# A change to a kernel

A Trainium2 kernel in Tile for eight cores. Each change is traced through the code before it is run; then its result is given, and at the end why.

## The reference

~~~python
import numpy as np
import jax
import jax.numpy as jnp
def _softmax(x, axis=-1):
    return jax.nn.softmax(x, axis=axis)
def _gelu(x):
    return jax.nn.gelu(x, approximate=True)
def _silu(x):
    return jax.nn.silu(x)
def _sigmoid(x):
    return jax.nn.sigmoid(x)
def _layernorm(x, axis=-1, eps=1e-05):
    m = jnp.mean(x, axis=axis, keepdims=True)
    v = jnp.var(x, axis=axis, keepdims=True)
    return (x - m) / jnp.sqrt(v + eps)
def _scatter_add(tgt, idx, src, axis=0):
    return tgt.at[idx].add(src)
def _segment_sum(src, seg, n):
    return jax.ops.segment_sum(src, seg, n)
kernel_name = 'mk_seq_postln_d1_jaxref_r4_a902ff'
def setup_float32(seed: int=0):
    np.random.seed(seed)
    _w = jnp.asarray
    def _L0_attn_setup():
        import jax, jax.numpy as jnp
        import numpy as np
        DIM = 256
        N_HEADS = 16
        HEAD_DIM = DIM // N_HEADS
        SCALE = HEAD_DIM ** (-0.5)
        key = jax.random.key(0)
        k1, k2, k3 = jax.random.split(key, 3)
        x = jax.random.normal(k1, (4, 512, DIM), dtype=jnp.float32)
        w_qkv = jax.random.normal(k2, (DIM, 3 * DIM), dtype=jnp.float32) * DIM ** (-0.5)
        w_proj = jax.random.normal(k3, (DIM, DIM), dtype=jnp.float32) * DIM ** (-0.5)
        b_proj = jnp.zeros((DIM,), dtype=jnp.float32)
        return {'x': x, 'w_qkv': w_qkv, 'w_proj': w_proj, 'b_proj': b_proj}
    _L0_attn_in = _L0_attn_setup()
    def _L0_ffn_setup():
        import jax, jax.numpy as jnp
        import numpy as np
        B, C, D = (2, 512, 256)
        I = 512
        E, K = (8, 2)
        CF = 1.25
        key = jax.random.key(0)
        k1, k2, k3, k4 = jax.random.split(key, 4)
        scale = 0.02
        return {'hidden_states': jax.random.normal(k1, (B, C, D), jnp.float32), 'Wg': jax.random.normal(k2, (E, D), jnp.float32) * scale, 'W1': jax.random.normal(k3, (E, D, 2 * I), jnp.float32) * scale, 'W2': jax.random.normal(k4, (E, I, D), jnp.float32) * scale}
    _L0_ffn_in = _L0_ffn_setup()
    _d = {'L0_attn_x': _L0_attn_in['x'], 'L0_attn_w_qkv': _L0_attn_in['w_qkv'], 'L0_attn_w_proj': _L0_attn_in['w_proj'], 'L0_attn_b_proj': _L0_attn_in['b_proj'], 'L0_ffn_Wg': _L0_ffn_in['Wg'], 'L0_ffn_W1': _L0_ffn_in['W1'], 'L0_ffn_W2': _L0_ffn_in['W2']}
    _x0 = _d['L0_attn_x']
    _d['L0_attn_x'] = jax.random.normal(jax.random.fold_in(jax.random.key(0), 1), (32, 512, 256), dtype=_x0.dtype)
    del _x0
    return _d
def reference_float32(L0_attn_x, L0_attn_w_qkv, L0_attn_w_proj, L0_attn_b_proj, L0_ffn_Wg, L0_ffn_W1, L0_ffn_W2):
    def _L0_attn_ref(x, w_qkv, w_proj, b_proj):
        import jax, jax.numpy as jnp
        import numpy as np
        DIM = 256
        N_HEADS = 16
        HEAD_DIM = DIM // N_HEADS
        SCALE = HEAD_DIM ** (-0.5)
        b, s, d = x.shape
        qkv = (x @ w_qkv).reshape(b, s, 3, N_HEADS, HEAD_DIM)
        q, k, v = jnp.moveaxis(qkv, 2, 0)
        scores = jnp.einsum('bqhd,bkhd->bhqk', q, k) * SCALE
        attn = jax.nn.softmax(scores, axis=-1)
        out = jnp.einsum('bhqk,bkhd->bqhd', attn, v).reshape(b, s, d)
        return out @ w_proj + b_proj
    def _L0_ffn_ref(hidden_states, Wg, W1, W2):
        import jax, jax.numpy as jnp
        import numpy as np
        B, C, D = (2, 512, 256)
        I = 512
        E, K = (8, 2)
        CF = 1.25
        Bx, Cx, d = hidden_states.shape
        N = Bx * Cx
        cap = int(N * K * CF / E)
        x = hidden_states.reshape(N, d)
        logits = x @ Wg.T
        top_v, top_i = jax.lax.top_k(logits, K)
        gates = jax.nn.softmax(top_v, axis=-1)
        flat_e = top_i.reshape(N * K)
        gates_f = gates.reshape(N * K)
        tok = jnp.repeat(jnp.arange(N), K)
        onehot = jax.nn.one_hot(flat_e, E, dtype=jnp.int32)
        pos = jnp.cumsum(onehot, axis=0) - 1
        pos_f = jnp.take_along_axis(pos, flat_e[:, None], axis=1)[:, 0]
        keep = pos_f < cap
        pos_safe = jnp.where(keep, pos_f, cap)
        exp_batches = jnp.zeros((E, cap, d), x.dtype).at[flat_e, pos_safe].set(x[tok], mode='drop')
        h = jnp.einsum('ecd,edf->ecf', exp_batches, W1)
        inp, gate = jnp.split(h, 2, axis=-1)
        h = jax.nn.gelu(inp, approximate=False) * gate
        exp_out = jnp.einsum('eci,eid->ecd', h, W2)
        gathered = exp_out[flat_e, jnp.minimum(pos_safe, cap - 1)]
        contrib = jnp.where(keep, gates_f, 0.0)[:, None] * gathered
        out = jax.ops.segment_sum(contrib, tok, num_segments=N)
        return out.reshape(Bx, Cx, d)
    x = L0_attn_x
    x = _layernorm(x + _L0_attn_ref(x, L0_attn_w_qkv, L0_attn_w_proj, L0_attn_b_proj), axis=-1)
    x = _layernorm(x + _L0_ffn_ref(x, L0_ffn_Wg, L0_ffn_W1, L0_ffn_W2), axis=-1)
    return x
_drawn_inputs = setup_float32
def setup_float32(seed=0):
    import zlib
    import numpy as np
    out = dict(_drawn_inputs(seed))
    spreads = {'L0_attn_b_proj': (0.0, 0.1)}
    factors = {'L0_ffn_Wg': 3.652, 'L0_ffn_W1': 3.188, 'L0_ffn_W2': 3.181}
    for name, (base, spread) in spreads.items():
        noise = np.random.default_rng([zlib.crc32(name.encode()), seed]).standard_normal(out[name].shape)
        drawn = base * np.exp(spread * noise) if base else spread * noise
        out[name] = jnp.asarray(drawn.astype(out[name].dtype))
    for name, factor in factors.items():
        out[name] = (out[name] * factor).astype(out[name].dtype)
    return out
def setup_inputs():
    return {k: jnp.asarray(v).astype(jnp.bfloat16) for k, v in setup_float32(0).items()}
def reference(**inputs):
    out = reference_float32(**{k: v.astype(jnp.float32) for k, v in inputs.items()})
    return jax.tree.map(lambda v: v.astype(jnp.bfloat16), out)
~~~

## The kernel

This version passes the check below. Parts that the changes do not touch are left out, as marked.

~~~python
from concourse import mybir, bass
from concourse.bass import IndirectOffsetOnAxis
from concourse.ap import dram_disjoint_views
from concourse.libnrt import PhysicalAddress
from concourse.replica_groups import get_dma_mask_from_physical, logical_to_physical_core_id
BF = mybir.dt.bfloat16
F32 = mybir.dt.float32
I32 = mybir.dt.int32
U32 = mybir.dt.uint32
AF = mybir.ActivationFunctionType
ALU = mybir.AluOpType
AX = mybir.AxisListType
ET = mybir.EngineType
EPS = 1e-5
NB = 4
NT = 16
NU = 2
UB = NB // NU
UT = NT // NU
R = 512 * UB
R1 = R + 128
NJ = 2 * UT + 7
# ... lines 23 to 29 stand in the diff
WHY = "the value is clamped or a count where it is made"
def input_shard_spec():
    return {"L0_attn_x": (("core_a", "core_b", "hbm"), None, None)}
def kernel(tc, ins, outs):
    nc = tc.nc
    x_d = ins["L0_attn_x"]
    wqkv_d = ins["L0_attn_w_qkv"]
    wp_d = ins["L0_attn_w_proj"]
    bp_d = ins["L0_attn_b_proj"]
    wg_d = ins["L0_ffn_Wg"]
    w1_d = ins["L0_ffn_W1"]
    w2_d = ins["L0_ffn_W2"]
    out = outs[0]
    from contextlib import ExitStack
    st = ExitStack()
    cp = st.enter_context(tc.sbuf_pool(name="const", bufs=1))
    ps = st.enter_context(tc.tile_pool(name="ps", bufs=1, space=bass.MemoryType.PSUM))
    dr = st.enter_context(tc.tile_pool(name="dr", bufs=1, space=bass.MemoryType.DRAM))
    def pm(shape, dt=F32):
        return ps.tile(shape, dt, tag="m", bufs=3, name="m")
    V, G, S, P = nc.vector, nc.gpsimd, nc.scalar, nc.tensor
    def rsqrt(out_, var, n, pool):
        hv = pool.tile([128, n], F32, name="hv", bufs=2)
        V.tensor_scalar(hv[:], var, EPS, None, op0=ALU.add)
        sh = pool.tile([128, n], I32, name="sh", bufs=2)
        V.tensor_scalar(sh[:], hv[:].bitcast(I32), 1, None, op0=ALU.arith_shift_right)
        V.tensor_scalar(hv[:], hv[:], -0.5, None, op0=ALU.mult)
        y = pool.tile([128, n], F32, name="yn", bufs=2)
        V.tensor_scalar(y[:].bitcast(I32), sh[:], -1.0, 1597463007.0, op0=ALU.mult, op1=ALU.add)
        yield
        for i in range(3):
            t = pool.tile([128, n], F32, name="tn", bufs=2)
            V.tensor_tensor(t[:], y[:], y[:], op=ALU.mult)
            V.tensor_tensor(t[:], t[:], hv[:], op=ALU.mult)
            V.scalar_tensor_tensor(y[:] if i < 2 else out_, t[:], 1.5, y[:], op0=ALU.add, op1=ALU.mult)
            yield
    x_sb = [cp.tile([128, 4, 256], BF, name=f"x_sb{b}") for b in range(NB)]
# ... lines 67 to 69 left out
    wq_raw = cp.tile([128, 2, 768], BF, name="wq_raw")
    nc.scalar.dma_start(out=wq_raw[:], in_=wqkv_d.rearrange("(c p) f -> p c f", p=128))
    for b in range(1, NB):
        load_x(b)
    wp_pad = cp.tile([128, 4, 264], BF, name="wp_pad")
    G.memset(wp_pad[:], 0.0)
    wp_v = wp_d.rearrange("(m q a p r) d -> p q r m a d", m=2, q=2, a=2, p=2)
    wg_raw = cp.tile([8, 256], BF, name="wg_raw")
    brow = cp.tile([1, 8], BF, name="brow")
    bias = cp.tile([128, 256], BF, name="bias")
    bT = cp.tile([128, 2], BF, name="bT")
# ... lines 81 to 84 left out
    nc.scalar.dma_start(out=bias[:], in_=bp_d[:].unsqueeze(0).to_broadcast([128, 256]))
    nc.scalar.dma_start(out=bT[:], in_=bp_d.rearrange("(c p) -> p c", p=128))
    ident = cp.tile([128, 128], BF, name="ident")
    G.memset(ident[:], 0.0)
    G.affine_select(out=ident[:], in_=ident[:], compare_op=ALU.not_equal, fill=1.0, base=0,
                    pattern=[[-1, 128]], channel_multiplier=1)
    hrow = cp.tile([128, 4], F32, name="hrow")
    for a in range(4):
        V.tensor_reduce(hrow[:, a:a + 1], ident[:].rearrange("p (j a r) -> p j a r", a=4, r=16)[:, :, a, :],
                        axis=AX.XY, op=ALU.add)
    v_aug = [cp.tile([128, 4, 16, 32], BF, name=f"v_aug{b}") for b in range(2)]
    for b in range(2):
        G.memset(v_aug[b][:], 1.0)
    upper = cp.tile([128, 128], BF, name="upper")
    G.memset(upper[:], 0.0)
    G.affine_select(out=upper[:], in_=upper[:], compare_op=ALU.is_ge, fill=1.0, base=0,
                    pattern=[[-1, 128]], channel_multiplier=1)
    ones = cp.tile([128, 128], BF, name="ones")
    V.memset(ones[:], 1.0)
    it = cp.tile([128, 8], I32, name="it")
# ... lines 105 to 112 stand in the diff
    V.tensor_copy(jt[:], itj[:])
    itr = cp.tile([128, 8, 8], I32, name="itr")
# ... lines 115 to 125 stand in the diff
    mv = cp.tile([128, NT, 2], F32, name="mv")
    rstd = cp.tile([128, NT], F32, name="rstd")
# ... lines 128 to 136 stand in the diff
    hs = cp.tile([128, JA, 2, 512], BF, name="hs")
    wall = cp.tile([128, 8, 3072], BF, name="wall")
    wallf = wall[:].rearrange("p e f -> p (e f)")
    xs_d = [dr.tile([8 * R1 + 128, 256], BF, name=f"xs_d{u}") for u in range(NU)]
# ... lines 141 to 146 stand in the diff
    def setup_proj():
        for c in range(2):
            t = pm([128, 8], BF)
            P.transpose(t[:], wg_raw[:, 128 * c:128 * c + 128], ident[0:8, 0:8])
            V.tensor_copy(wgT[:, c, :], t[:])
        yield 500
        for g in range(4):
            t = pm([128, 2, 128], BF)
            for c in range(2):
                P.transpose(t[:, c, :], wp_pad[:, g, 128 * c:128 * c + 128], ident[:])
            wpT = ap.tile([128, 2, 128], BF, name="wpT", bufs=2)
            V.tensor_copy(wpT[:], t[:])
            yield 500
            t2 = pm([128, 8])
            for c in range(2):
                P.matmul(t2[:], lhsT=wpT[:, c, :], rhs=wgT[:, c, :], start=c == 0, stop=c == 1)
            V.tensor_copy(wp_pad[:, g, 256:264], t2[:])
        yield 500
        t = pm([1, 8])
        for c in range(2):
            P.matmul(t[:], lhsT=bT[:, c:c + 1], rhs=wgT[:, c, :], start=c == 0, stop=c == 1)
        V.tensor_copy(brow[:], t[:])
# ... lines 169 to 175 stand in the diff
        if len(chain) >= 2:
# ... lines 177 to 185 stand in the diff
            chained(G.dma_start(out=dst, in_=src))
    T = {"guard": False}
    def few(n, g):
        return g if T["guard"] else n
    def prep_items(b):
        def xt():
            xT = ap.tile([128, 2, 512], BF, name="xT", bufs=few(3, 1))
            T["xT", b] = xT
            for c in range(2):
                t = pm([128, 512], BF)
                for k in range(4):
                    P.transpose(t[:, 128 * k:128 * k + 128], x_sb[b][:, k, 128 * c:128 * c + 128], ident[:])
                V.tensor_copy(xT[:, c, :], t[:])
                yield 512
        def v(k):
            xT = T["xT", b]
            t = pm([128, 2, 256])
            for s in range(2):
# ... lines 204 to 216 left out
        def k(m):
# ... lines 218 to 223 left out
            kf = ap.tile([128, 512], BF, name="kf", bufs=few(2, 1))
            V.tensor_copy(kf[:], t[:])
            for a in range(4):
                V.tensor_scalar(T["k", b][:, 4 * m + a, :], kf[:], hrow[:, a:a + 1], None, op0=ALU.mult)
        return dict(x=xt(), q0=q(0), k0=k(0), v0=v(0), v2=v(2), q1=q(1), k1=k(1))
    def prep_order(d):
        return [d[k] for k in ("x", "q0", "k0", "v0", "v2", "q1", "k1")]
# ... lines 231 to 237 left out
    def small(n=1):
        while dq and n > 0:
            try:
                next(dq[0])
# ... lines 242 to 244 left out
    def pump(cols):
        while queue and cols > 0:
            try:
                cols -= next(queue[0])
# ... lines 249 to 252 left out
    def run(*gens):
        for g in gens:
            for _ in g:
                pass
    def prep_guard(b):
        xT = T["xT", b]
        indcol = ap.tile([128, 1], F32, name="indcol")
        V.tensor_reduce(indcol[:], ident[:].rearrange("p (j r) -> p j r", r=32)[:, :, 16], axis=AX.X, op=ALU.add)
        pads = []
        for i in range(2):
            dst = ap.tile([128, 8, 512], BF, name="k", bufs=2)
            for g in range(4):
# ... lines 265 to 276 left out
                else:
                    V.tensor_scalar(dst[:, g, :], t[:], indcol[:], None, op0=ALU.add)
            pads.append(dst)
        qT, kT = pads
        for qt in range(4):
            mx = ap.tile([128, 16], F32, name="mx", bufs=1)
            for h in range(16):
# ... lines 284 to 287 left out
                V.tensor_reduce(mx[:, h:h + 1], t[:], axis=AX.X, op=ALU.max)
            mm = ap.tile([128, 16, 32], BF, name="mm", bufs=1)
            V.memset(mm[:], 0.0)
            V.tensor_scalar(mm[:, :, 16], mx[:], -1.0, None, op0=ALU.mult)
# ... lines 292 to 294 left out
            V.tensor_tensor(qT[:, 0:4, 128 * qt:128 * qt + 128], qT[:, 0:4, 128 * qt:128 * qt + 128], t[:], op=ALU.add)
        T["q", b], T["k", b] = qT, kT
    def attention(b, plan, guard=False):
        pend = None
        def av_step(g, kc, es):
# ... lines 300 to 305 left out
            if kc == 3:
                a = ap.tile([128, 512], F32, name="avs", bufs=few(5, 3))
# ... lines 308 to 312 left out
                last = b == NB - 1 and g >= 2 and not guard
                if last:
                    dq.insert(0, normalise_here(b, g, a))
                if g % 2 == 0:
                    T["a"] = a
                else:
                    normalise(b, g - 1, [T["a"], a], dd, last)
        def normalise(b, g, aa, dd, last):
            dn = den[:, 2 * b + g // 2, :]
            s = {}
            def load():
                nc.sync.dma_start(out=dn, in_=dd[:].rearrange("h (a f) -> (h a) f", f=32))
            def rec():
                r = ap.tile([128, 32], F32, name="rec", bufs=few(3, 1))
                V.reciprocal(r[:], dn)
                s["rd"] = dr.tile([8, 512], F32, name="rd", bufs=3)
                nc.sync.dma_start(out=s["rd"][:].rearrange("h (a f) -> (h a) f", f=32), in_=r[:])
            def back():
                s["rb"] = ap.tile([128, 2, 512], F32, name="rb", bufs=1)
                for j in range(4):
                    nc.sync.dma_start(out=s["rb"][32 * j:32 * j + 32, :, :],
# ... lines 334 to 340 stand in the diff
            if guard:
                for _, f in todo:
                    f()
            else:
                late.extend(todo)
        def normalise_here(b, g, a):
            rf = ap.tile([128, 512], F32, name="rf", bufs=1)
            V.stream_shuffle(rf[:], a[:], [16 + i % 16 for i in range(32)])
            yield
# ... lines 350 to 356 stand in the diff
        steps = [(g, kc) for g in range(4) for kc in range(4)]
        def scores(g, kc, pr):
            if True:
                sc = ps.tile([128, 2, 512], F32, tag="sc", bufs=2, name="sc")
                for jj in range(2):
                    if guard:
                        rows, gq, gk = slice(32 * (2 * pr + jj), 32 * (2 * pr + jj) + 32), g, g
                    else:
                        rows, gq, gk = slice(64 * jj, 64 * jj + 64), g // 2, 2 * g + pr
                    P.matmul(sc[:, jj, :], lhsT=T["k", b][rows, gk, 128 * kc:128 * kc + 128],
                             rhs=T["q", b][rows, gq, :], start=True, stop=True)
                e = ap.tile([128, 2, 512], BF, name="e", bufs=few(6, 4))
                S.activation(e[:], sc[:], AF.Exp, scale=0.25)
            return e
        for s, (g, kc) in enumerate(steps):
            for w in plan.get(s, []):
                if callable(w):
                    w()
                else:
                    queue.append(w)
# ... lines 377 to 386 left out
            if plan.get("drain") == s:
# ... lines 388 to 395 left out
    def tail_items(b, tag=""):
        def residual():
            xb = ap.tile([128, 4, 256], F32, name="xb", bufs=1)
            G.tensor_tensor(xb[:], x_sb[b][:], bias[:].unsqueeze(1).to_broadcast([128, 4, 256]), op=ALU.add)
            T["xb", b] = xb
            yield 0
        def proj(k):
            n = 4 * b + k
            xT = T["xT", b]
            y = pm([128, 264])
            for g in range(4):
                P.matmul(y[:], lhsT=T["oT", b, g][:, 128 * k:128 * k + 128], rhs=wp_pad[:, g, :], start=g == 0, stop=False)
                yield 264
            P.matmul(y[:, 256:264], lhsT=ones[0:1, :], rhs=brow[:], start=False, stop=False)
            for c in range(2):
                P.matmul(y[:, 256:264], lhsT=xT[:, c, 128 * k:128 * k + 128], rhs=wgT[:, c, :], start=False, stop=c == 1)
            yield 100
            z = ap.tile([128, 256], F32, name="z1", bufs=4)
            T["z1", n] = z
            V.tensor_tensor(z[:], y[:, 0:256], T["xb", b][:, k, :], op=ALU.add)
            V.tensor_copy(lraw[:, n, :], y[:, 256:264])
# ... lines 417 to 435 stand in the diff
        return a.unsqueeze(1).to_broadcast([128, n, 8])
    def t8(name, n=4):
        return rp.tile([128, n, 8], F32, name=name, bufs=1)
    def tn(name, n=4):
# ... lines 440 to 495 stand in the diff
        for k in range(2):
# ... lines 497 to 508 stand in the diff
                tc.add_to_no_dep_group(key, i.ins)
        th = tn("th")
        S.activation(th[:], d[:], AF.Tanh, scale=-0.5)
        yield
# ... lines 513 to 521 stand in the diff
        tcum = rp.tile([128, 8], F32, name="tcum", bufs=1)
        V.tensor_tensor_scan(tcum[:], ones[:, 0:8], tf[:], 0.0, op0=ALU.mult, op1=ALU.add)
        yield
        ge = rp.tile([1, NJ, 8], F32, name="ge", bufs=1)
        V.tensor_tensor(ge[:], tcum[0:1, :].unsqueeze(1).to_broadcast([1, NJ, 8]),
                        jt[:].unsqueeze(2).to_broadcast([1, NJ, 8]), op=ALU.is_le)
        ef = rp.tile([1, NJ], F32, name="ef", bufs=1)
        V.tensor_reduce(ef[:], ge[:], axis=AX.X, op=ALU.add)
        yield
        V.tensor_scalar(ef[:], ef[:], 7.0, None, op0=ALU.min)
        V.tensor_scalar(wreg[u][:], ef[:], 3072.0, None, op0=ALU.mult)
        V.scalar_tensor_tensor(ef[:], ge[:, :, 7], 1000.0, ef[:], op0=ALU.mult, op1=ALU.add)
        V.tensor_tensor(ge[:], ge[:], tf[0:1, :].unsqueeze(1).to_broadcast([1, NJ, 8]), op=ALU.mult)
        yield
        bf = rp.tile([1, NJ], F32, name="bf", bufs=1)
        V.tensor_reduce(bf[:], ge[:], axis=AX.X, op=ALU.add)
        V.tensor_tensor(bf[:], jt[:], bf[:], op=ALU.subtract)
        V.tensor_scalar(bf[:], bf[:], 128.0, None, op0=ALU.mult)
        yield
# ... lines 541 to 547 stand in the diff
        n = min(8, NJ - j0)
        return nc.values_load_multi_w_load_instructions(t[0:1, j0:j0 + n], engines=[eng], min_val=0, max_val=hi,
                                                        skip_runtime_bounds_check_because=WHY)[1]
    def moe_regs(u, what):
        pe, sp = [], []
        for j0 in range(0, NJ, 8):
            pe.extend(regs(wreg[u], j0, ET.PE, 7 * 3072))
            if what == "all":
                sp.extend(regs(rreg[u], j0, ET.SP, 8 * R1))
        return pe, sp
    def moe0(u, j, rg):
        xg = rp.tile([128, 256], BF, name="xg", bufs=6)
        nc.sync.dma_start(out=xg[:], in_=xs_d[u][bass.ds(rg[1][j], 128), :])
        T["xg", u, j] = xg
    def moe1a(u, j):
        xg = T["xg", u, j]
        t = pm([128, 2, 128], BF)
        for c in range(2):
            P.transpose(t[:, c, :], xg[:, 128 * c:128 * c + 128], ident[:])
        xgT = rp.tile([128, 2, 128], BF, name="xgT", bufs=4)
        V.tensor_copy(xgT[:], t[:])
        T["xgT", u, j] = xgT
    def moe1b(u, j, rg, direct):
        pe, xgT = rg[0], T["xgT", u, j]
# ... lines 572 to 576 left out
        for i in range(2):
            for c in range(2):
                P.matmul(hh[i], lhsT=xgT[:, c, :], rhs=wallf[:, bass.ds(pe[j] + (c * 1024 + i * 512), 512)],
                         start=c == 0, stop=c == 1)
                yield 512
        if direct:
            gl = rp.tile([128, 512], BF, name="gl", bufs=2)
            S.activation(gl[:], hh[0], AF.Gelu)
            hm = rp.tile([128, 512], BF, name="hm", bufs=3)
            V.tensor_tensor(hm[:], gl[:], hh[1], op=ALU.mult)
# ... lines 587 to 591 left out
    def moe2a(u, j):
# ... lines 593 to 595 left out
        hT = rp.tile([128, 4, 128], BF, name="hT", bufs=3)
        S.copy(hT[:], t[:])
        T["hT", u, j] = hT
    def moe2b(u, j, rg):
        pe, hT = rg[0], T["hT", u, j]
        y = pm([128, 256])
        for c in range(4):
            P.matmul(y[:], lhsT=hT[:, c, :], rhs=wallf[:, bass.ds(pe[j] + (2048 + c * 256), 256)], start=c == 0, stop=c == 3)
        ysb = rp.tile([128, 256], BF, name="ysb", bufs=4)
        S.copy(ysb[:], y[:])
        nc.sync.dma_start(out=yviews[u][j][128 * j:128 * j + 128, :], in_=ysb[:])
    def early(u, rg, n):
        for j in range(n):
            moe0(u, j, rg())
        yield 1 << 20
        yield 1 << 20
        moe1a(u, 0)
        yield 256
        for j in range(n):
            if j + 1 < n:
                moe1a(u, j + 1)
                yield 256
            yield from moe1b(u, j, rg(), False)
    def pipeline(work, rg, at={}, rate=3):
        full = [w for w in work if not w[2]]
        done = [0, 0]
        def ahead(k, n):
            while done[k] < min(n, len(full)):
                u, j, _ = full[done[k]]
                if k == 0:
                    moe0(u, j, rg[u])
# ... lines 627 to 629 left out
        ahead(0, 4)
        ahead(1, 2)
        seen = 0
        for i in range(len(work) + 2):
            for f in at.get(i, []):
                f()
            if i < len(work) and not work[i][2]:
                seen += 1
                ahead(0, seen + 4)
                ahead(1, seen + 1)
                run(moe1b(work[i][0], work[i][1], rg[work[i][0]], True))
            small(1)
            if 1 <= i <= len(work):
                moe2a(*work[i - 1][:2])
            small(1)
            if i >= 2:
                u, j, _ = work[i - 2]
                moe2b(u, j, rg[u])
# ... lines 648 to 654 stand in the diff
    ax = ExitStack()
    ap = ax.enter_context(tc.sbuf_pool(name="ap", bufs=1))
    pr = [prep_items(b) for b in range(NB)]
    rg = {}
    def names(b, *keys):
        return [pr[b][k] for k in keys]
    def front(*gens):
        return lambda: queue.__setitem__(slice(0, 0), list(gens))
    def plan(**kw):
        return {int(k[1:]) if k[0] == "w" else k: v for k, v in kw.items()}
    def settle(b):
        run(*prep_order(pr[b]))
    def rg0():
        need("table", 0)
        rg[0] = moe_regs(0, "all")
    run(*names(0, "x", "q0", "k0"))
# ... lines 671 to 681 stand in the diff
    bad = cp.tile([128, 1], BF, name="bad")
    def in_range():
        b1 = rp.tile([128, 2], F32, name="b1")
        dall = den[:].rearrange("p a f -> p (a f)")
        V.tensor_reduce(b1[:, 0:1], dall, axis=AX.X, op=ALU.max)
        V.tensor_reduce(b1[:, 1:2], dall, axis=AX.X, op=ALU.min)
        yield
        b2 = rp.tile([128, 2], F32, name="b2")
        V.tensor_scalar(b2[:, 0:1], b1[:, 0:1], DEN_HI, None, op0=ALU.is_gt)
        V.tensor_scalar(b2[:, 1:2], b1[:, 1:2], DEN_LO, None, op0=ALU.is_lt)
        V.tensor_tensor(bad[:], b2[:, 0:1], b2[:, 1:2], op=ALU.add)
        yield
        fp = pm([128, 1])
        P.matmul(fp[:], lhsT=ones[:], rhs=bad[:], start=True, stop=True)
        yield
        V.tensor_copy(ctot[:, 8:9], fp[:])
    call = mp.tile([128, 8, 9], F32, name="call")
# ... lines 699 to 705 stand in the diff
            cc.wait_inc(recv, inc, acquire=[call[:]])
        yield
        yield
        yield
# ... lines 710 to 725 stand in the diff
            sf = mp.tile([128, UT], F32, name="gsf", bufs=2)
            V.tensor_reduce(sf[:], w[:], axis=AX.X, op=ALU.add)
            V.tensor_copy(gsl[u, k][:], sf[:])
            yield
# ... lines 730 to 736 stand in the diff
            V.tensor_tensor(w[:], kp[:], oh[k][:, sl, :], op=ALU.mult)
            sf = mp.tile([128, UT], F32, name="gsf", bufs=2)
            V.tensor_reduce(sf[:], w[:], axis=AX.X, op=ALU.add)
            V.tensor_tensor(gt[k][:, sl], gt[k][:, sl], sf[:], op=ALU.mult)
            yield
    fin = mp.tile([128, NT, 256], BF, name="fin")
    def gather(u, n0):
        r = []
        for k in range(2):
            rk = mp.tile([128, 256], BF, name=f"r{k}", bufs=8)
            G.indirect_dma_start(out=rk[:], out_offset=None, in_=ys_d[u][:, :],
                                 in_offset=IndirectOffsetOnAxis(ap=gsl[u, k][:, n0:n0 + 1], axis=0))
            r.append(rk)
        T["r", u, n0] = r
    def combine(u, n0, w=4):
        zs, mv2 = [], mp.tile([128, w, 2], F32, name="mv2", bufs=2)
        for i in range(w):
            n = UT * u + n0 + i
            r = T["r", u, n0 + i]
            z = mp.tile([128, 256], F32, name="z", bufs=6)
            V.scalar_tensor_tensor(z[:], r[0][:], gt[0][:, n:n + 1], x1[:, n, :], op0=ALU.mult, op1=ALU.add)
            V.scalar_tensor_tensor(z[:], r[1][:], gt[1][:, n:n + 1], z[:], op0=ALU.mult, op1=ALU.add)
# ... lines 759 to 762 left out
            zs.append(z)
            yield
        rr2 = mp.tile([128, w], F32, name="rr2", bufs=2)
        yield from rsqrt(rr2[:], mv2[:, :, 1], w, mp)
        for i in range(w):
            V.tensor_scalar(fin[:, UT * u + n0 + i, :], zs[i][:], mv2[:, i, 0:1], rr2[:, i:i + 1], op0=ALU.subtract, op1=ALU.mult)
            yield
    def ship(cc, pieces):
        outv = [out[4 * r:4 * r + 4].rearrange("b (t p) d -> p (b t) d", p=128) for r in range(8)]
        for arm in tc.SwitchCoreId([ET.Pool, ET.SP], n=256):
# ... lines 773 to 789 left out
    def rg1():
        need("table", 1)
        rg[1] = moe_regs(1, "all")
    def later():
        yield from in_range()
        yield from exchange()
        for u in range(NU):
            yield from gather_slots(u)
            yield from gates(u)
        T["gates",] = True
    def gelu_mults():
        for j in range(JA):
            V.tensor_tensor(hs[:, j, 0, :], hs[:, j, 0, :], hs[:, j, 1, :], op=ALU.mult)
            yield
        T["hs",] = True
    def tail3():
        need("oT", 3, 3)
        run(*tail_items(3))
        dq.append(gelu_mults())
        dq.append(later())
    def first_half():
        need("gates")
        for n in range(UT):
# ... lines 813 to 816 left out
    work = [(0, j, False) for j in range(JA, NJ)] + [(0, j, True) for j in range(JA)] + [(1, j, False) for j in range(NJ)]
    at = {3: [tail3], NJ - JA - 5: [rg1], NJ - JA: [lambda: need("hs")],
          NJ + 4: [first_half], NJ + 8: [lambda: dq.extend([combine(0, 0), combine(0, 4)])]}
    pipeline(work, rg, at)
# ... lines 821 to 823 left out
    V.tensor_reduce(gf[:], call[0:1, :, 8], axis=AX.X, op=ALU.add)
    fi = mp.tile([1, 1], I32, name="fi")
    V.tensor_copy(fi[:], gf[:])
    _, (flag,) = nc.values_load_multi_w_load_instructions(fi[:], min_val=0, max_val=1024, skip_runtime_bounds_check_because=WHY)
    with tc.If(flag > 0):
        T["guard"] = True
        with tc.sbuf_pool(name="apx", bufs=1) as ap:
            for b in range(NB):
# ... lines 832 to 834 left out
                attention(b, {}, True)
                run(*tail_items(b, "x"))
                small(1 << 20)
        rgx = {u: moe_regs(u, "all") for u in range(NU)}
        pipeline([(u, j, False) for u in range(NU) for j in range(NJ)], rgx)
        run(exchange())
        for u in range(NU):
            run(gather_slots(u), gates(u))
        for n in range(UT):
# ... lines 844 to 847 left out
    ev = ep.tile([128, 8, NT, 256], BF, name="ev")
    with tc.collective(replica_groups=[list(range(8))], shared_outs=[ev[:]], sems=6) as cc:
        ship(cc, [(0, 4, cc.sems[0]), (4, 4, cc.sems[1])])
        for n in range(UT):
# ... lines 852 to 855 left out
~~~

## The check

Each version is built for the chip and then run in the instruction-level simulator with its race detector on. The run must end, and the outputs must be finite and agree with the reference within bounds. A version can fail by a data race, a semaphore race, a deadlock, NaN or inf, wrong values, a read of memory that it has not written, or a refusal by the build. The simulator fills memory that was never written with NaN and refuses most reads of bytes that still belong to an earlier tile. Tile gives a tile its slot at its first write; tiles of one tag take their slots in the order in which the code first writes them, while other ready work may be reordered; a deadlock over slots is found when the kernel is built.

## Change 1, to the kernel above

~~~diff
--- before.py
+++ after.py
@@ -23,7 +23,7 @@
 CAP = 5120
 DEN_LO = 1e-24
 DEN_HI = 1e33
-JA = 4
+JA = 5
 HP = 400
 SYNC = mybir.DependencyInfo(mybir.DependencyClass.Sync, mybir.DependencyReason.DATA)
 NOSYNC = mybir.DependencyInfo(mybir.DependencyClass.NoSync, mybir.DependencyReason.DATA)
@@ -105,8 +105,12 @@
     G.iota(it[:], pattern=[[-1, 8]], base=8, channel_multiplier=0)
     w8 = cp.tile([128, 8], F32, name="w8")
     V.tensor_copy(w8[:], it[:])
+    i8 = cp.tile([128, 8], F32, name="i8")
+    V.tensor_scalar(i8[:], w8[:], -1.0, 8.0, op0=ALU.mult, op1=ALU.add)
     er = cp.tile([128, 8], F32, name="er")
-    V.tensor_scalar(er[:], w8[:], -float(R1), 8.0 * R1, op0=ALU.mult, op1=ALU.add)
+    V.tensor_scalar(er[:], i8[:], float(R1), None, op0=ALU.mult)
+    negh = cp.tile([128, 4], F32, name="negh")
+    V.memset(negh[:], -0.5)
     itj = cp.tile([1, NJ], I32, name="itj")
     G.iota(itj[:], pattern=[[1, NJ]], base=0, channel_multiplier=0)
     jt = cp.tile([1, NJ], F32, name="jt")
@@ -115,11 +119,9 @@
     G.iota(itr[:], pattern=[[1, 8], [-1, 8]], base=0, channel_multiplier=0)
     tri = cp.tile([128, 8, 8], F32, name="tri")
     V.tensor_scalar(tri[:], itr[:], 0.0, None, op0=ALU.is_gt)
-    reset = cp.tile([128, 8, 4], F32, name="reset")
+    reset = cp.tile([128, 8, 5], F32, name="reset")
     V.memset(reset[:], 1.0)
     V.memset(reset[:, :, 0:1], 0.0)
-    zero8 = cp.tile([128, 8], F32, name="zero8")
-    V.memset(zero8[:], 0.0)
     zero = cp.tile([128, 256], BF, name="zero")
     V.memset(zero[:], 0.0)
     x1 = cp.tile([128, NT, 256], BF, name="x1")
@@ -128,9 +130,12 @@
     lraw = cp.tile([128, NT, 8], F32, name="lraw")
     den = cp.tile([128, 8, 32], F32, name="den")
     oh = [cp.tile([128, NT, 8], F32, name=f"oh{k}") for k in range(2)]
-    pos = cp.tile([128, NT, 8], F32, name="pos")
+    slot = cp.tile([128, NT, 8], F32, name="slot")
+    tidx = cp.tile([128, NT, 8], U32, name="tidx")
+    tval = cp.tile([128, NT, 8], F32, name="tval")
     gt = [cp.tile([128, NT], F32, name=f"gt{k}") for k in range(2)]
-    cnt = [cp.tile([128, 8], F32, name=f"cnt{b}") for b in range(NB)]
+    cum = [cp.tile([128, 8, 5], F32, name=f"cum{b}") for b in range(NB)]
+    cnt = [c[:, :, 4] for c in cum]
     tb = [cp.tile([128, 8], F32, name=f"tb{u}") for u in range(NU)]
     wreg = [cp.tile([1, NJ], I32, name=f"wreg{u}") for u in range(NU)]
     rreg = [cp.tile([1, NJ], I32, name=f"rreg{u}") for u in range(NU)]
@@ -141,6 +146,9 @@
     ys_d = [dr.tile([NJ * 128, 256], BF, name=f"ys_d{u}") for u in range(NU)]
     for u in range(NU):
         nc.sync.dma_start(out=xs_d[u][8 * R1:, :], in_=zero[:])
+        for e in range(8):
+            nc.sync.dma_start(out=xs_d[u][e * R1:e * R1 + R1, :].rearrange("(p n) d -> p n d", p=128), in_=zero[:].unsqueeze(1).to_broadcast([128, R1 // 128, 256]))
+    xviews = [dram_disjoint_views(xs_d[u], 9) for u in range(NU)]
     yviews = [dram_disjoint_views(ys_d[u], NJ) for u in range(NU)]
     wgT = cp.tile([128, 2, 8], BF, name="wgT")
     swg = cp.tile([128, 8], F32, name="swg")
@@ -169,7 +177,7 @@
         t = pm([128, 8])
         for c in range(2):
             P.matmul(t[:], lhsT=ones[:], rhs=wgT[:, c, :], start=c == 0, stop=c == 1)
-        V.tensor_copy(swg[:], t[:])
+        V.tensor_scalar(swg[:], t[:], -1.0, None, op0=ALU.mult)
         yield 200
     chain = []
     def chained(i):
@@ -177,9 +185,13 @@
             tc.add_manual_dep(i.ins, chain[-2].ins.name, SYNC, reason="small transfers stay quick")
         chain.append(i)
     def clear_xs(u):
-        for e in range(8):
-            chained(G.dma_start(out=xs_d[u][e * R1:e * R1 + R1, :].rearrange("(p n) d -> p n d", p=128),
-                                in_=zero[:].unsqueeze(1).to_broadcast([128, R1 // 128, 256])))
+        er_ = rp.tile([1, 8], I32, name="crow", bufs=1)
+        V.tensor_copy(er_[:], cnt[u * UB + UB - 1][0:1])
+        yield
+        rr = nc.values_load_multi_w_load_instructions(er_[:], engines=[ET.SP], min_val=0, max_val=8 * R1 - 128,
+                                                      skip_runtime_bounds_check_because=WHY)[1]
+        for e, r in enumerate(rr):
+            nc.sync.dma_start(out=xviews[u][e][bass.ds(r, 128), :], in_=zero[:])
     def load_expert(e):
         for dst, src in ((wall[:, e, 0:2048].rearrange("p (c f) -> p c f", c=2), w1_d[e].rearrange("(c p) f -> p c f", p=128)),
                          (wall[:, e, 2048:3072].rearrange("p (c d) -> p c d", c=4), w2_d[e].rearrange("(c p) d -> p c d", p=128))):
@@ -334,7 +346,7 @@
                                       in_=s["rd"][:].rearrange("(i j) q -> j i q", j=4)[j].unsqueeze(0).to_broadcast([32, 2, 512]))
             def scale():
                 for i, a in enumerate(aa):
-                    oT = ap.tile([128, 512], BF, name="oT", bufs=few(6, 4))
+                    oT = ap.tile([128, 512], BF, name="oT", bufs=few(5, 4))
                     V.tensor_tensor(oT[:], a[:], s["rb"][:, i, :], op=ALU.mult)
                     T["oT", b, g + i] = oT
             todo = [[1, load]] if last else [[1, load], [3, rec], [5, back], [7, scale]]
@@ -350,7 +362,7 @@
             for c in range(4):
                 V.reciprocal(rf[:, 128 * c:128 * c + 128], rf[:, 128 * c:128 * c + 128])
                 yield
-            oT = ap.tile([128, 512], BF, name="oT", bufs=few(6, 4))
+            oT = ap.tile([128, 512], BF, name="oT", bufs=few(5, 4))
             V.tensor_tensor(oT[:], a[:], rf[:], op=ALU.mult)
             T["oT", b, g] = oT
             yield
@@ -417,19 +429,28 @@
             bn = ap.tile([128, 6], F32, name="bn", bufs=4)
             V.bn_stats(bn[:], z[:])
             V.bn_aggr(mv[:, n, :], bn[:])
+            V.scalar_tensor_tensor(lraw[:, n, :], swg[:], mv[:, n, 0:1], lraw[:, n, :], op0=ALU.mult, op1=ALU.add)
+            V.max(tval[:, n, :], lraw[:, n, :])
+            V.max_index(tidx[:, n, :], tval[:, n, :], lraw[:, n, :])
             if k == 3:
                 dq.append(post(b, tag))
-        def post(b, tag):
-            sl = slice(4 * b, 4 * b + 4)
-            yield from rsqrt(rstd[:, sl], mv[:, sl, 1], 4, ap)
-            for n in range(4 * b, 4 * b + 4):
-                V.tensor_scalar(x1[:, n, :], T["z1", n][:], mv[:, n, 0:1], rstd[:, n:n + 1], op0=ALU.subtract, op1=ALU.mult)
-                if n % 2:
-                    yield
-            yield from route(b, tag)
-            if b % UB == UB - 1:
-                yield from table(b // UB, tag)
         return [residual()] + [proj(k) for k in range(4)]
+    def post(b, tag):
+        sl = slice(4 * b, 4 * b + 4)
+        ve = rp.tile([128, 4], F32, name="ve", bufs=2)
+        V.tensor_scalar(ve[:], mv[:, sl, 1], EPS, None, op0=ALU.add)
+        G.tensor_tensor(rstd[:, sl], ve[:], negh[:], op=ALU.pow)
+        r = route(b, tag)
+        for _ in range(3):
+            next(r)
+            yield
+        for n in range(4 * b, 4 * b + 4):
+            V.tensor_scalar(x1[:, n, :], T["z1", n][:], mv[:, n, 0:1], rstd[:, n:n + 1], op0=ALU.subtract, op1=ALU.mult)
+            if n % 2:
+                yield
+        yield from r
+        if b % UB == UB - 1:
+            yield from table(b // UB, tag)
     def bc(a, n=4):
         return a.unsqueeze(2).to_broadcast([128, n, 8])
     def bce(a, n=4):
@@ -440,56 +461,36 @@
         return rp.tile([128, n], F32, name=name, bufs=1)
     def route(b, tag):
         u, sl = b // UB, slice(4 * b, 4 * b + 4)
-        lg = t8("lg")
-        V.tensor_tensor(lg[:], bc(mv[:, sl, 0]), bce(swg[:]), op=ALU.mult)
-        V.tensor_tensor(lg[:], lraw[:, sl, :], lg[:], op=ALU.subtract)
-        V.tensor_tensor(lg[:], lg[:], bc(rstd[:, sl]), op=ALU.mult)
-        yield
-        top = []
-        src = lg
+        first = b % UB == 0
+        V.tensor_copy(cum[b][:, :, 0], er[:] if first else cnt[b - 1])
+        idx = rp.tile([128, 4, 2], F32, name="idx", bufs=1)
+        V.tensor_copy(idx[:], tidx[:, sl, 0:2])
         for k in range(2):
-            m = tn(f"m{k}")
-            V.tensor_reduce(m[:], src[:], axis=AX.X, op=ALU.max)
-            eq = t8(f"eq{k}")
-            V.tensor_tensor(eq[:], src[:], bc(m[:]), op=ALU.is_equal)
-            V.tensor_tensor(eq[:], eq[:], bce(w8[:]), op=ALU.mult)
-            yield
-            c = tn(f"c{k}")
-            V.tensor_reduce(c[:], eq[:], axis=AX.X, op=ALU.max)
-            V.tensor_tensor(oh[k][:, sl, :], bce(w8[:]), bc(c[:]), op=ALU.is_equal)
-            top.append(m)
-            if k == 0:
-                l2 = t8("l2")
-                V.scalar_tensor_tensor(l2[:], oh[0][:, sl, :], -1e30, lg[:], op0=ALU.mult, op1=ALU.add)
-                src = l2
-            yield
+            V.tensor_tensor(oh[k][:, sl, :], bce(i8[:]), bc(idx[:, :, k]), op=ALU.is_equal)
+        yield
         sel = rp.tile([128, 4, 8], BF, name="sel", bufs=1)
         V.tensor_tensor(sel[:], oh[0][:, sl, :], oh[1][:, sl, :], op=ALU.add)
+        d = tn("d")
+        V.tensor_tensor(d[:], tval[:, sl, 1], tval[:, sl, 0], op=ALU.subtract)
         yield
         pre = pm([128, 2, 4, 8])
         P.matmul(pre[:, 0].rearrange("p t e -> p (t e)"), lhsT=upper[:], rhs=sel[:].rearrange("p t e -> p (t e)"), start=True, stop=True)
         P.matmul(pre[:, 1].rearrange("p t e -> p (t e)"), lhsT=ones[:], rhs=sel[:].rearrange("p t e -> p (t e)"), start=True, stop=True)
         yield
-        totc = rp.tile([128, 8, 4], F32, name="totc", bufs=1)
-        V.tensor_copy(totc[:], pre[:, 1].rearrange("p t e -> p e t"))
-        cum = rp.tile([128, 8, 4], F32, name="cum", bufs=1)
-        V.tensor_tensor_scan(cum[:].rearrange("p e t -> p (e t)"), reset[:].rearrange("p e t -> p (e t)"),
-                             totc[:].rearrange("p e t -> p (e t)"), 0.0, op0=ALU.mult, op1=ALU.add)
-        yield
-        carry = zero8 if b % UB == 0 else cnt[b - 1]
-        ps_ = pos[:, sl, :]
-        V.tensor_tensor(ps_, cum[:].rearrange("p e t -> p t e"), totc[:].rearrange("p e t -> p t e"), op=ALU.subtract)
-        V.tensor_tensor(ps_, ps_, pre[:, 0], op=ALU.add)
-        V.tensor_tensor(ps_, ps_, bce(carry[:]), op=ALU.add)
-        V.tensor_tensor(cnt[b][:], carry[:], cum[:, :, 3], op=ALU.add)
-        yield
-        slotf = t8("slotf")
-        V.tensor_tensor(slotf[:], ps_, bce(er[:]), op=ALU.add)
+        c5 = rp.tile([128, 8, 5], F32, name="c5", bufs=1)
+        V.tensor_copy(c5[:, :, 0], cum[b][:, :, 0])
+        V.tensor_copy(c5[:, :, 1:5], pre[:, 1].rearrange("p t e -> p e t"))
+        V.tensor_tensor_scan(cum[b][:].rearrange("p e t -> p (e t)"), reset[:].rearrange("p e t -> p (e t)"),
+                             c5[:].rearrange("p e t -> p (e t)"), 0.0, op0=ALU.mult, op1=ALU.add)
+        V.tensor_tensor(slot[:, sl, :], cum[b][:, :, 0:4].rearrange("p e t -> p t e"), pre[:, 0], op=ALU.add)
+        yield
+        V.tensor_tensor(d[:], d[:], rstd[:, sl], op=ALU.mult)
         slots = []
         ws = [t8(f"w{k}") for k in range(2)]
         sfs = [tn(f"sf{k}") for k in range(2)]
         for k in range(2):
-            V.tensor_tensor(ws[k][:], slotf[:], oh[k][:, sl, :], op=ALU.mult)
+            V.tensor_tensor(ws[k][:], slot[:, sl, :], oh[k][:, sl, :], op=ALU.mult)
+        yield
         for k in range(2):
             V.tensor_reduce(sfs[k][:], ws[k][:], axis=AX.X, op=ALU.add)
         yield
@@ -497,12 +498,9 @@
             si = rp.tile([128, 4], U32, name=f"si{k}", bufs=2)
             V.tensor_copy(si[:], sfs[k][:])
             slots.append(si)
-        d = tn("d")
-        V.tensor_tensor(d[:], top[1][:], top[0][:], op=ALU.subtract)
-        yield
         for n in range(4):
             for k in range(2):
-                i = G.indirect_dma_start(out=xs_d[u][:, :], out_offset=IndirectOffsetOnAxis(ap=slots[k][:, n:n + 1], axis=0),
+                i = G.indirect_dma_start(out=xviews[u][8][:, :], out_offset=IndirectOffsetOnAxis(ap=slots[k][:, n:n + 1], axis=0),
                                          in_=x1[:, 4 * b + n, :], in_offset=None)
                 key = f"scatter{u}{tag}"
                 tc.declare_no_dep(i.ins, group=key, reason="every assignment has a slot of its own")
@@ -513,9 +511,8 @@
         V.tensor_scalar(gt[0][:, sl], th[:], 0.5, 0.5, op0=ALU.mult, op1=ALU.add)
         V.tensor_scalar(gt[1][:, sl], th[:], -0.5, 0.5, op0=ALU.mult, op1=ALU.add)
     def table(u, tag=""):
-        c = cnt[u * UB + UB - 1]
         ti = rp.tile([128, 8], I32, name="ti", bufs=1)
-        V.tensor_scalar(ti[:], c[:], 127.0, None, op0=ALU.add)
+        V.scalar_tensor_tensor(ti[:], cnt[u * UB + UB - 1], 127.0, er[:], op0=ALU.add, op1=ALU.subtract)
         V.tensor_scalar(ti[:], ti[:], 7, None, op0=ALU.arith_shift_right)
         tf = rp.tile([128, 8], F32, name="tf", bufs=1)
         V.tensor_copy(tf[:], ti[:])
@@ -541,7 +538,7 @@
         V.scalar_tensor_tensor(bf[:], ef[:], float(R1), bf[:], op0=ALU.mult, op1=ALU.add)
         V.tensor_scalar(rreg[u][:], bf[:], 8.0 * R1, None, op0=ALU.min)
         V.tensor_tensor(tb[u][:], tcum[:], tf[:], op=ALU.subtract)
-        V.tensor_scalar(tb[u][:], tb[u][:], 128.0, None, op0=ALU.mult)
+        V.scalar_tensor_tensor(tb[u][:], tb[u][:], 128.0, er[:], op0=ALU.mult, op1=ALU.subtract)
         T["table", u] = True
         yield
     def regs(t, j0, eng, hi):
@@ -648,7 +645,6 @@
             small(rate - 2)
     for e in range(8):
         load_expert(e)
-    clear_xs(0)
     rp = st.enter_context(tc.sbuf_pool(name="rp", bufs=1))
     man = st.enter_context(tc.manual_schedule(engines={ET.PE, ET.SP, ET.DVE, ET.Activation}))
     mp = st.enter_context(tc.sbuf_pool(name="mp", bufs=1))
@@ -671,11 +667,11 @@
     attention(0, plan(w0=names(0, "v0", "v2"), drain=0, w1=names(0, "q1", "k1"), w3=[setup_proj()],
                       w6=list(prep_order(pr[1]))))
     settle(1)
-    attention(1, plan(w0=prep_order(pr[2]), w8=[lambda: clear_xs(1), front(*tail_items(0))]))
+    attention(1, plan(w0=prep_order(pr[2]), w8=[front(*tail_items(0))]))
     settle(2)
     attention(2, plan(w0=prep_order(pr[3]), w8=[front(*tail_items(1))]))
     settle(3)
-    attention(3, plan(w6=[rg0, early(0, lambda: rg[0], JA)], w8=[front(*tail_items(2))]))
+    attention(3, plan(w5=[rg0, early(0, lambda: rg[0], JA)], w8=[front(*tail_items(2))]))
     def all_late():
         while late:
             late.pop(0)[1]()
@@ -699,7 +695,7 @@
     ctot = mp.tile([128, 9], F32, name="ctot")
     prev = mp.tile([128, NU, 8], F32, name="prev")
     def exchange():
-        V.tensor_tensor(ctot[:, 0:8], cnt[UB - 1][:], cnt[NB - 1][:], op=ALU.add)
+        V.tensor_tensor(ctot[:, 0:8], cnt[UB - 1], cnt[NB - 1], op=ALU.add)
         with tc.collective(replica_groups=[list(range(8))], shared_outs=[call[:]], sems=1) as cc:
             (recv,) = cc.sems
             inc = cc.remote_dma_broadcast_einops(call[:], ctot[:], remote_sem=recv, repeat="R p f -> S p R f")
@@ -710,16 +706,20 @@
         yield
         pid = V.partition_id()
         lower = mp.tile([128, 8, 8], F32, name="lower")
+        V.scalar_tensor_tensor(call[:, :, 0:8], er[:].unsqueeze(1).to_broadcast([128, 8, 8]), -2.0, call[:, :, 0:8],
+                               op0=ALU.mult, op1=ALU.add)
         V.tensor_tensor(lower[:], call[:, :, 0:8].rearrange("p r e -> p e r"),
                         tri[:, bass.ds(pid, 1), :].to_broadcast([128, 8, 8]), op=ALU.mult)
         V.tensor_reduce(prev[:, 0, :], lower[:], axis=AX.X, op=ALU.add)
-        V.tensor_tensor(prev[:, 1, :], prev[:, 0, :], cnt[UB - 1][:], op=ALU.add)
+        V.tensor_tensor(prev[:, 0, :], prev[:, 0, :], er[:], op=ALU.subtract)
+        V.tensor_tensor(prev[:, 1, :], prev[:, 0, :], cnt[UB - 1], op=ALU.add)
+        V.tensor_tensor(prev[:, 1, :], prev[:, 1, :], er[:], op=ALU.subtract)
         yield
     gsl = {(u, k): mp.tile([128, UT], U32, name=f"gs{u}{k}") for u in range(NU) for k in range(2)}
     def gather_slots(u):
         sl = slice(UT * u, UT * u + UT)
         yrow = mp.tile([128, UT, 8], F32, name="yrow", bufs=1)
-        V.tensor_tensor(yrow[:], pos[:, sl, :], bce(tb[u][:], UT), op=ALU.add)
+        V.tensor_tensor(yrow[:], slot[:, sl, :], bce(tb[u][:], UT), op=ALU.add)
         for k in range(2):
             w = mp.tile([128, UT, 8], F32, name="gw", bufs=2)
             V.tensor_tensor(w[:], yrow[:], oh[k][:, sl, :], op=ALU.mult)
@@ -730,7 +730,7 @@
     def gates(u):
         sl = slice(UT * u, UT * u + UT)
         kp = mp.tile([128, UT, 8], F32, name="kp", bufs=1)
-        V.tensor_tensor(kp[:], pos[:, sl, :], bce(prev[:, u, :], UT), op=ALU.add)
+        V.tensor_tensor(kp[:], slot[:, sl, :], bce(prev[:, u, :], UT), op=ALU.add)
         V.tensor_scalar(kp[:], kp[:], float(CAP), None, op0=ALU.is_lt)
         for k in range(2):
             w = mp.tile([128, UT, 8], F32, name="gw", bufs=2)
~~~

### Trace

1. Hunks in order.
   - `JA` 4→5.
   - `i8`, a new `er`, `negh`.
   - `reset` [128,8,5]; `zero8` gone.
   - `slot` for `pos`; new `tidx`, `tval`; `cum[b]`, with `cnt` now views of column 4.
   - Sixteen zeroing DMAs on sync; `xviews`.
   - `swg` negated; `clear_xs` becomes a generator, and both printed calls go.
   - Tag `oT` 6→5.
   - Top-8 per tile in `proj`; `post` at kernel scope with a GpSimd `pow`; `route` rewritten.
   - `table`, `tb`, `exchange`, `gather_slots`, `gates` corrected for `er`.
   - `rg0` at w5.

2. Constants. `w8[e] = 8-e`, so `i8[e] = -w8+8 = e`. With UB=2, R=1024 and R1=1152, `er[e] = 1152e`, the same values as before. `reset` has zero at t=0 of each expert and one at t=1..4, which matches the 40-element scan.

3. Who clears `xs_d` now? The calls `clear_xs(0)` and `lambda: clear_xs(1)` are removed, and no printed line calls the generator, so its register loads never run. The new loop writes `xs_d[u][e * R1:e * R1 + R1, :]` for e=0..7, that is rows 0..1151 up to 8064..9215. The older line writes 9216..9343. All 9344 rows are written. The shape is [128,9,256] on both sides, bf16 to bf16 on the sync queue, with no cast. Does `moe0` meet unwritten rows? Its largest start is 8*R1=9216, plus 127 gives 9343, which is written.

4. Is the zeroing ordered before the scatter? The zeroing goes through `xs_d[u]`, the scatter through `xviews[u][8]`, and the reads again through `xs_d[u]`. The Trainium skill says two DMAs are ordered only by the completion semaphore, so Tile must see the overlap. The kernel already writes `yviews[u][j]` and gathers from `ys_d[u][:, :]`, so view and base have to be linked for those bytes. Here the base is written first and the view second, and all scatters share one view. The no-dependency group covers scatters only, not the zeroing. Nothing printed shows the tracker losing the base write, though the body of `dram_disjoint_views` is not printed. This stays the riskiest access.

5. Routing input. `swg` holds minus the column sum of `wgT`, written in `setup_proj` during attention 0, before any `proj`. The new line gives `lraw = swg*mean + lraw`, the old logit without `rstd`. `rstd` is positive, so the ranking is unchanged. `V.max` takes 8 values into 8 sorted values, and `V.max_index` writes U32 places. Operands are SBUF fp32, one instruction after another on DVE under Tile's semaphores. `idx` converts columns 0 and 1 to fp32, and `oh[k]` compares them with `i8`. The sign holds: `d = tval1 - tval0`, later times `rstd`, then tanh at -0.5, so `gt[0]` is at least one half.

6. `pow`: `ve` is variance plus 1e-5 in `rp`, `negh` is -0.5 and written by memset, and all three operands are [128,4] fp32 in SBUF, where GpSimd may work. The Trainium skill does not say which ALU operations GpSimd accepts. The base is positive, so no NaN. Does the order hold? The first `x1` use of `rstd` comes three yields after the `pow`, and Tile adds the wait.

7. Slots by hand, expert 3, b=0: `cum[0][:,3,0]=3456`. With totals 30, 35, 28, 33 the scan gives 3456, 3486, 3521, 3549, 3582. `slot` takes columns 0..3 plus the exclusive prefix from `upper` (one where column exceeds row). The first token of tile 1 gets 3486, right. b=1 starts from `cnt[0]`=3582. b=2 has `b % UB == 0` and restarts at 3456, in its own `xs_d[1]`. A count never exceeds 1024, so a slot stays below 3456+1152.

8. `c5[:, :, 0]` reads `cum[b][:,:,0]` before the scan rewrites it with the same value. `slot` has one PSUM operand, `pre[:, 0]`, so the one-PSUM-input rule is kept.

9. Do all users of the offset remove it?
   - `table`: `(cnt+127)-er` is the count plus 127, exact in fp32.
   - `tb`: `(tcum-tf)*128-er`, added to `slot`, leaves position plus block base.
   - `ctot` = 2er plus counts, and `call` gets -2er after the receive wait, only in columns 0..7, so column 8's flag survives.
   - `prev[0]` = lower sum minus er. `prev[1]` = prev[0] + (er+count0) - er.
   - `slot + prev` is the old `pos + prev` in both units.

10. Lifetime of `pre`: its PE write is at route's third step, and three more yields (the hand-back and two pairs of `x1`) come before its copy. Tag `m` has three slots. Meanwhile a `proj`, `v`, `q` or `k` may hold one tile across yields, and `moe1b` in `early` two. `dq` runs one generator at its head. With `pre` that can fill all three slots, but `moe1b` and `route` ask for no further `m` tile before theirs are copied out, so no cycle appears.

11. `z1` has 4 slots. `x1` now follows three yields instead of four, so the next batch's `z1` is released no later.

12. Tag `oT` with 5. Batch b holds four, and `oT(b+1,0)` takes the fifth. `oT(b+1,1)` needs `oT(b,0)` released, whose last reader is the g=0 matmul of `proj(3)`. DVE and PE are in manual order, so an early `scale` could hang. `tail_items(b)` goes to the queue's front at step 8. Group 1 ends at step 7, `normalise` follows about a step later, and `scale` carries count 7, so about step 15. A pump of 400 columns takes two 264-column yields, so four projections need about ten pumps. If there are two pumps a step that ends near step 13. The pump calls are in left-out lines, so the margin cannot be proven. In attention 3, `early` starts at w5, but `front` places tail 2 ahead of it, and the same count holds. `oT(3,2)` and `oT(3,3)` come after that release.

13. JA=5: `early` makes five loads in tag `xg` with 6 slots; each is consumed by its `moe1a`. `hs` has five entries, and `gelu_mults` loops over JA. NJ=23: the full list has 18 entries for unit 0. `rg1` is at i=13, and index 18 is first loaded when seen+4=19, at i=14, after `rg[1]` exists. `need("hs")` sits at 18, where the stored blocks start. `rg0` at w5 calls `need("table", 0)`, which post(1) supplies from attention 2.

14. Space: `hs` adds 2048 bytes, `tidx`, `tval` and `cum` 1536, the rest little. `oT` returns 1024, and the dropped route and `rsqrt` tiles close to 1 KiB. Net growth is under 2 KiB; the total cannot be formed from the printed lines.

15. Weighing. The arithmetic carries `er` through consistently, and no certain fault was found. Possible ones, by which is met first: a slot deadlock on `oT` or a space refusal at build, then a race between zeroing and scatter. The riskiest new access is the scatter through `xviews[u][8]` over rows zeroed through `xs_d[u]`; what closes it is the base-and-view tracking that `in_=ys_d[u][:, :]` already needs after the `yviews` stores. The forecast is a pass.

Verdict before the run: it passes the check (chance of passing: 73 in 100).

### Result

The version passed the check.

## Why change 1 passed

A near version produced NaN or inf:

~~~text
concourse.bass_interp.WorkerFailure: Worker process crashed during simulation: 1 (exit code 1), 2 (exit code 1), 3 (exit code 1), 4 (exit code 1), 5 (exit code 1), 6 (exit code 1), 7 (exit code 1), 8 (exit code 1)
Worker 1 raised bass_rust.NonfiniteError: xs_d0_197 has 22784 nan elements, 69.53125%
(The other workers' errors are in this exception's `raised`, and on stderr.)
~~~

From that version to this one:

~~~diff
--- before.py
+++ after.py
@@ -147,4 +147,6 @@
     for u in range(NU):
         nc.sync.dma_start(out=xs_d[u][8 * R1:, :], in_=zero[:])
+        for e in range(8):
+            nc.sync.dma_start(out=xs_d[u][e * R1:e * R1 + R1, :].rearrange("(p n) d -> p n d", p=128), in_=zero[:].unsqueeze(1).to_broadcast([128, R1 // 128, 256]))
     xviews = [dram_disjoint_views(xs_d[u], 9) for u in range(NU)]
     yviews = [dram_disjoint_views(ys_d[u], NJ) for u in range(NU)]
~~~

The riskiest place is the padding of a partly filled block. The scatter writes only rows that hold an assignment, while `moe0` always reads 128 rows with `bass.ds(rg[1][j], 128)`. The tail of an expert's last block must therefore be written by something else.

The older calls of `clear_xs` are removed, and no printed line runs the new generator. What keeps the tail finite is the loop on `xs_d[u][e * R1:e * R1 + R1, :]`. Eight experts of 1152 rows, plus the 128 rows from `8 * R1`, cover all 9344 rows. In the passing kernel before the change, `clear_xs(0)` and `clear_xs(1)` did this.

The near version lacks exactly that loop. Its message reports 22784 NaN elements in `xs_d0_197`, 69.53125%. At 256 per row that is 89 of 128 rows, so 39 rows were scattered and the rest never written. The reader is not named; it is likely the load in `moe0`. The deciding rule is the check's: never-written memory holds NaN.

The zeroing must also precede the scatter, although one goes through the base and the other through a view. The run reports no race there. A chip run of the near version is not run.

The trace in hindsight. Step 3 decided it: it saw that the clearing generator is never run and that the new loop, with the older line, writes every row the loads can reach. Step 4 saw the ordering between base and view, but rested on the unprinted body of `dram_disjoint_views`; the clean run settles that for the simulator. Step 12's pump count rested on left-out lines, and the result settles that no slot deadlock on `oT` arises. Step 6's doubt over `pow` on GpSimd and step 14's space are settled for build and simulator only.

To carry over. When a change drops the code that clears a scatter buffer, check that every row which fixed-size block loads can reach is still written by a line that actually runs, and that this write is ordered before the scatter.
